# A change to a kernel

A Trainium2 kernel in raw Bass. Each change is traced through the code before it is run; then its result is given, and at the end why.

## The inputs

From the reference program:

~~~python
kernel_name = 'mk_audio_tower_d2_tok_audfeat256_r4_2e3963'
~~~

The reference program's inputs, by name, type and shape:

~~~text
x: float32 [128, 256, 64]
L0_tok_w: float32 [5, 1, 64]
L0_tok_b: float32 [64]
L0_tok_gamma: float32 [64]
L0_tok_beta: float32 [64]
L0_tok_alpha: float32 [64]
L0_attn_W: float32 [64, 64]
L0_ffn_Wq_pk: float32 [64, 512]
L0_ffn_pk_keys: float32 [2, 64, 8, 32]
L0_ffn_Wq: float32 [64, 512]
L0_ffn_keys_table: float32 [32768, 64]
L0_ffn_values_table: float32 [32768, 64]
L0_ffn_Wo: float32 [512, 64]
L1_attn_Wqkv: float32 [64, 192]
L1_attn_Wout: float32 [64, 64]
L1_attn_bout: float32 [64]
L1_attn_gamma: float32 [64]
L1_attn_beta: float32 [64]
L1_ffn_gamma: float32 [64]
L1_ffn_beta: float32 [64]
L1_ffn_Wr: float32 [64, 8]
L1_ffn_br: float32 [8]
L1_ffn_W1: float32 [8, 64, 128]
L1_ffn_b1: float32 [8, 128]
L1_ffn_W2: float32 [8, 128, 64]
L1_ffn_b2: float32 [8, 64]
~~~

## The kernel

This version passes the check below. Parts that the changes do not touch are left out, as marked.

~~~python
from contextlib import ExitStack
# ... lines 2 to 7 stand in the diff
ACT = mybir.ActivationFunctionType
AX = mybir.AxisListType
B, T_IN, C = 128, 256, 64
TAPS, STRIDE = 5, 2
T = T_IN // STRIDE
PAD_LOW = ((T - 1) * STRIDE + TAPS - T_IN) // 2
HEADS, SIDES, SUBKEYS, DKEY = 8, 2, 64, 32
GROUPS = SIDES * HEADS
TOPK = 16
KV = 2 * C
# ... lines 18 to 23 stand in the diff
_off = 0
for _r0, _rows in ((0, 1), (1, 1), (2, 1), (3, 1), (4, 1), (5, 3), (8, 8)):
    _w = TOPK // (_r0 + 1)
    SEGMENTS.append((_r0, _rows, _w, _off))
    _off += _rows * _w
CAND = _off
ROWS = {}
_at = 0
for _name, _n in (("conv_w", TAPS * C), ("conv_b", C), ("tok_gamma", C), ("tok_beta", C), ("tok_alpha", C),
                  ("bout", C), ("l1_gamma", C), ("l1_beta", C), ("ffn_gamma", C), ("ffn_beta", C),
                  ("br", E), ("b2", E * C)):
# ... lines 35 to 42 stand in the diff
    def sem(name):
        return ctx.enter_context(nc.semaphore(name))
    def psum(name, shape):
        return ctx.enter_context(nc.psum_tensor(name, shape, F32))
    row = sb("row_consts", [T, ROW_WORDS])
    ident = sb("ident", [128, 128])
# ... lines 49 to 55 stand in the diff
    score_w = sb("score_w", [C, GROUPS * SUBKEYS])
    wq_sb = sb("wq_sb", [C, HEADS * C])
    wo_sb = sb("wo_sb", [128, HEADS * C // 128, C])
    wqkv_sb = sb("wqkv_sb", [C, 3 * C])
    wout_sb = sb("wout_sb", [C, L1_HEADS, C])
    wr_sb = sb("wr_sb", [C, E])
    w1_sb = sb("w1_sb", [C, E, HID])
    b1_sb = sb("b1_sb", [HID, E])
    w2_sb = sb("w2_sb", [HID, E, C])
# ... lines 65 to 68 left out
    taps = sb("taps", [T, TAPS, C])
# ... lines 70 to 80 left out
    yn, neg_part = taps[:, 0, :], taps[:, 1, :]
# ... lines 82 to 89 left out
    top = sb("top", [T, SIDES, HEADS, TOPK])
    top_i = sb("top_i", [T, SIDES, HEADS, TOPK], U32)
    top_f = sb("top_f", [T, SIDES, HEADS, TOPK])
    sim_rest = sb("sim_rest", [T, GROUPS, SUBKEYS])
    cand = sb("cand", [T, HEADS, CAND])
    cand_rest = sb("cand_rest", [T, HEADS, CAND])
    cand_i = sb("cand_i", [T, HEADS, CAND])
# ... lines 97 to 104 stand in the diff
    fin_e = sb("fin_e", [T, HEADS, TOPK])
# ... lines 106 to 124 stand in the diff
    b_rstd0 = sb("b_rstd0", [T, 1])
    b_log = sb("b_log", [T, 1])
# ... lines 127 to 134 left out
    ek_t = sb("ek_t", [C, T])
    k_sum = sb("k_sum", [C, 1])
# ... lines 137 to 143 stand in the diff
    xn_t = sb("xn_t", [C, T])
    logit = sb("logit", [T, E])
# ... lines 146 to 150 left out
    gap_d = sb("gap_d", [T, 1])
    mix = sb("mix", [T, 2])
# ... lines 153 to 159 stand in the diff
    p_sim = psum("p_sim", [128, 1024])
    p_back = psum("p_back", [128, 512])
    p_x = psum("p_x", [128, 1024])
    p_y = psum("p_y", [128, 1024])
    consts_loaded = sem("consts_loaded")
    pool_consts = sem("pool_consts")
    pool_ones = sem("pool_ones")
# ... lines 167 to 185 left out
    sim_mm = sem("sim_mm")
    idx_ready = sem("idx_ready")
# ... lines 188 to 197 stand in the diff
    k_t_ready = sem("k_t_ready")
    s_mm = sem("s_mm")
# ... lines 200 to 231 left out
    y_mm = sem("y_mm")
    sums_free = sem("sums_free")
# ... lines 234 to 261 stand in the diff
            xb = x[b] if isinstance(b, int) else x[bass.ds(b, 1)].rearrange("o t c -> (o t) c")
            w = xwin[p]
# ... lines 264 to 268 left out
        def store(it, p):
            b = 2 * it + p
            ob = out[b] if isinstance(b, int) else out[bass.ds(b, 1)].rearrange("o t c -> (o t) c")
            sp.wait_ge(out_ready, b + 1)
# ... lines 273 to 275 left out
        sp.wait_ge(pool_ones, BUILT)
# ... lines 277 to 281 left out
        with sp.Fori(0, B // 2 - 2) as it:
# ... lines 283 to 286 left out
        for it in (B // 2 - 2, B // 2 - 1):
            for p in range(2):
                store(it, p)
        for p in range(2):
            sp.wait_ge(out_free[p], 16 * (B // 2 + 1))
    @block.gpsimd
    def _(pool):
        nc.gpsimd.memset(ident[:, :], 0.0).then_inc(pool_ones, 1)
        nc.gpsimd.memset(causal[:, :], 0.0).then_inc(pool_ones, 1)
        nc.gpsimd.memset(block8[:, :], 1.0).then_inc(pool_ones, 1)
# ... lines 297 to 302 stand in the diff
        nc.gpsimd.affine_select(out=causal[:, :], in_=causal[:, :], pattern=[[-1, T]], compare_op=ALU.is_ge,
                                fill=NEG, base=0, channel_multiplier=1).then_inc(pool_consts, 1)
        b8 = block8[:, :].rearrange("r (g j) -> r g j", g=L1_HEADS)
        nc.gpsimd.affine_select(out=b8, in_=b8, pattern=[[-8, L1_HEADS], [0, 8]], compare_op=ALU.is_ge,
                                fill=0.0, base=0, channel_multiplier=1).then_inc(pool_consts, 1)
# ... lines 308 to 325 stand in the diff
                        out=gath[p][:, h, k, :], out_offset=None, in_=table[:, :],
                        in_offset=bass.IndirectOffsetOnAxis(ap=idx[p][:, c:c + 1], axis=0),
                    ).then_inc(gathered[p][h], 16)
        with pool.Fori(0, B // 2) as it:
# ... lines 330 to 332 left out
    def _(dve):
        V = nc.vector
        V_sync = dve.drain
        def normalise(dst, src, mean, rstd):
            return V.tensor_scalar(dst, src, mean, rstd, ALU.subtract, ALU.mult)
        def newton(var, r0, tmp, dst):
            V.scalar_tensor_tensor(tmp[:, 0:1], r0[:, :], r0[:, 0:1], var[:, :], ALU.mult, ALU.mult)
            V_sync()
            V.tensor_scalar(tmp[:, 1:2], tmp[:, 0:1], -0.5, 1.5, ALU.mult, ALU.add)
            V_sync()
            V.tensor_tensor(dst[:, :], r0[:, :], tmp[:, 1:2], ALU.mult)
            V_sync()
        def front_var(src):
# ... lines 346 to 349 left out
            V.tensor_scalar(f_var[:, :], rowstat[:, 1:2], EPS, None, ALU.add).then_inc(f_var_ready, 1)
# ... lines 351 to 355 left out
        def back_var(src):
# ... lines 357 to 360 left out
            V.tensor_scalar(b_var[:, :], b_mv[:, 1:2], EPS, None, ALU.add).then_inc(b_var_ready, 1)
# ... lines 362 to 367 left out
        def conv(it, p):
            dve.wait_ge(x_loaded[p], 48 * it + 48)
            V.tensor_tensor(taps[:, :, :], xwin[p][:, :, :],
                            rc("conv_w").rearrange("t (k c) -> t k c", k=TAPS), ALU.mult).then_inc(conv_done, 1)
# ... lines 372 to 379 left out
        def deviation(it, p):
# ... lines 381 to 386 left out
            V.scalar_tensor_tensor(dev_sq[:, :], dev[:, :], dev[:, 0:1], rowstat[:, 1:2], ALU.mult,
                                   ALU.add).then_inc(dev_ready, 1)
        def variance(it, p):
            dve.wait_ge(var_ready, 2 * it + p + 1)
            V.tensor_scalar(f_var[:, :], p_front[:, 1:2], EPS_TOK, None, ALU.add).then_inc(f_var_ready, 1)
# ... lines 392 to 415 left out
        def tokens(it, p):
            for step in (conv, deviation, variance, prelu, norm1, add_attn0, norm2):
                step(it, p)
        def select(it, p, before):
            b = 2 * it + p
            hold(dve, sim_mm, b + 1)
            sim = p_sim[:, :].rearrange("t (g k) -> t g k", g=GROUPS)
            tops = top[:, :, :, :].rearrange("t s h k -> t (s h) k")
            tops_i = top_i[:, :, :, :].rearrange("t s h k -> t (s h) k")
            for g in range(GROUPS):
                V.max(tops[:, g, 0:8], sim[:, g, :])
            V_sync()
            for g in range(GROUPS):
                V.max_index(tops_i[:, g, 0:8], tops[:, g, 0:8], sim[:, g, :])
                V.match_replace(sim_rest[:, g, :], tops[:, g, 0:8], sim[:, g, :], NEG)
            V_sync()
            for g in range(GROUPS):
                V.max(tops[:, g, 8:16], sim_rest[:, g, :])
            V_sync()
            for g in range(GROUPS):
                V.max_index(tops_i[:, g, 8:16], tops[:, g, 8:16], sim_rest[:, g, :])
            V_sync()
            V.tensor_tensor(top_f[:, 0], top_i[:, 0], table_base[:, :, None].to_broadcast([T, HEADS, TOPK]),
                            ALU.add)
            V.tensor_scalar(top_f[:, 1], top_i[:, 1], float(SUBKEYS), None, ALU.mult)
            V_sync()
            for src, dst in ((top, cand), (top_f, cand_i)):
                for r0, n, w, off in SEGMENTS:
                    o = dst[:, :, off:off + n * w].rearrange("t h (r c) -> t h r c", r=n)
                    a = src[:, 0, :, r0:r0 + n, None].to_broadcast([T, HEADS, n, w])
                    c = src[:, 1, :, None, 0:w].to_broadcast([T, HEADS, n, w])
                    V.tensor_tensor(o, a, c, ALU.add)
            V_sync()
            for h in range(HEADS):
                V.max(fin[:, h, 0:8], cand[:, h, :])
            V_sync()
            for h in range(HEADS):
                V.max_index(pos_i[:, h, 0:8], fin[:, h, 0:8], cand[:, h, :])
                V.match_replace(cand_rest[:, h, :], fin[:, h, 0:8], cand[:, h, :], NEG)
            V_sync()
            for h in range(HEADS):
                V.max(fin[:, h, 8:16], cand_rest[:, h, :])
            V_sync()
            for h in range(HEADS):
                V.max_index(pos_i[:, h, 8:16], fin[:, h, 8:16], cand_rest[:, h, :])
            V_sync()
            V.tensor_copy(pos_f[:, :, :], pos_i[:, :, :])
# ... lines 463 to 494 stand in the diff
                variance(*ahead)
            dve.wait_ge(prob_ready, b + 1)
            V.reciprocal(row_inv[:, :], row_sum[:, :])
            V_sync()
# ... lines 499 to 505 stand in the diff
                norm1(*ahead)
            dve.wait_ge(wo_mm, b + 1)
# ... lines 508 to 528 stand in the diff
                            .to_broadcast([C, L1_HEADS, L1_HEADS, T // L1_HEADS]),
# ... lines 530 to 539 stand in the diff
            V.tensor_tensor(z[:, :], z[:, :], rc("l1_beta"), ALU.add)
            V_sync()
# ... lines 542 to 547 stand in the diff
            V.tensor_tensor(xn[:, :], xn[:, :], rc("ffn_gamma"), ALU.mult)
            V_sync()
            V.tensor_tensor(xn[:, :], xn[:, :], rc("ffn_beta"), ALU.add).then_inc(xn_ready, 1)
            dve.wait_ge(logit_mm, b + 1)
            V.tensor_tensor(logit[:, :], p_back[:, 192:192 + E], rc("br"), ALU.add)
# ... lines 553 to 556 left out
            V.tensor_tensor(gap[:, :], best[:, 1:2], best[:, 0:1], ALU.subtract).then_inc(gap_ready, 1)
# ... lines 558 to 561 left out
            V.tensor_scalar(gap_d[:, :], gap_e[:, :], 1.0, None, ALU.add)
# ... lines 563 to 565 left out
            V.tensor_tensor(mix[:, 1:2], mix[:, 0:1], gap_e[:, :], ALU.mult)
            V_sync()
            for j in range(2):
                V.tensor_scalar(pick[:, j, :], iota_e[:, :], best_f[:, j:j + 1], mix[:, j:j + 1],
                                ALU.is_equal, ALU.mult)
            V_sync()
            V.tensor_tensor(w_full[:, :], pick[:, 0, :], pick[:, 1, :], ALU.add)
            V_sync()
            dve.wait_ge(y_mm, b + 1)
            V.tensor_tensor(y_e[:, :, :], p_y[:, 0:512].rearrange("t (e c) -> t e c", e=E),
                            rc("b2").rearrange("t (e c) -> t e c", e=E), ALU.add).then_inc(sums_free, 1)
            V_sync()
            V.tensor_tensor(y_e[:, :, :], y_e[:, :, :], w_full[:, :, None].to_broadcast([T, E, C]), ALU.mult)
            V_sync()
            V.tensor_reduce(y_sum[:, :], y_e[:, :, :].rearrange("t e c -> t c e"), AX.X, ALU.add)
            V_sync()
            dve.wait_ge(out_free[p], 16 * it + 16)
            V.tensor_tensor(h_out[p][:, :], h3[:, :], y_sum[:, :], ALU.add).then_inc(out_ready, 1)
# ... lines 584 to 591 stand in the diff
        act.dma_start(w1_sb[:, :, :], w1).then_inc(consts_loaded, 16)
        act.dma_start(w2_sb[:, :, :], w2).then_inc(consts_loaded, 16)
        act.dma_start(b1_sb[:, :], b1_t).then_inc(consts_loaded, 16)
        A.preload_act_table_set("natural_log_exp_and_others")
        act.wait_ge(score_mm, 1)
        for c in range(2):
            last = A.copy(score_w[:, 512 * c:512 * c + 512], p_sim[0:C, 512 * c:512 * c + 512])
        last.then_inc(score_ready, 1)
        def root(var_sem, rstd_sem, count, var, log, rstd0):
            act.wait_ge(var_sem, count)
            A.activation(log[:, :], var[:, :], ACT.Ln)
            act.drain()
            A.activation(rstd0[:, :], log[:, :], ACT.Exp, scale=-0.5).then_inc(rstd_sem, 1)
        def queries(it, p):
            act.wait_ge(q_mm, 2 * it + p + 1)
            for c in range(2):
                last = A.activation(q_t[:, 4 * c:4 * c + 4, :].rearrange("d h t -> d (h t)"),
                                    p_x[0:C, 512 * c:512 * c + 512], ACT.Copy, scale=Q_SCALE)
            last.then_inc(q_ready, 1)
        def weigh(it, p, first, end):
            act.wait_ge(kv_w_ready, 2 * it + p + 1)
            for h in range(first, end):
                act.wait_ge(gathered[p][h], 16 * TOPK * it + 16 * TOPK)
                for k in range(TOPK):
                    last = A.activation(gath[p][:, h, k, :], gath[p][:, h, k, :], ACT.Copy,
                                        scale=kv_w[p][:, h, k:k + 1])
                last.then_inc(scaled, 1)
        def front_root(it, p, nth):
            root(f_var_ready, f_rstd_ready, 3 * (2 * it + p) + nth, f_var, f_log, f_rstd0)
        def gram_copies(it, p):
            act.wait_ge(gram_mm, 2 * it + p + 1)
            A.copy(gram[:, :], p_front[0:C, 256:320])
            A.copy(xh1_t[:, :], p_front[0:C, 128:256]).then_inc(gram_ready, 1)
        def attn_m_copy(it, p):
            act.wait_ge(attn_m_mm, 2 * it + p + 1)
            A.copy(attn_m[:, :], p_front[0:C, 320:384]).then_inc(attn_m_ready, 1)
        def xh2_copy(it, p):
            act.wait_ge(xh2_tr, 2 * it + p + 1)
            A.copy(xh2_t[p][:, :], p_front[0:C, 128:256]).then_inc(xh2_t_ready, 1)
        def tokens(it, p):
# ... lines 632 to 637 left out
        def select(it, p, before):
            if before is not None:
                queries(*before)
# ... lines 641 to 658 stand in the diff
            last.then_inc(k_t_ready, 1)
            act.wait_ge(neg_max_ready, b + 1)
            for h in range(HEADS):
                last = A.activation(prob[:, h, :], prob[:, h, :], ACT.Exp, bias=neg_max[:, h:h + 1],
                                    accum_out=row_sum[:, h:h + 1])
            last.then_inc(prob_ready, 1)
            if ahead is not None:
                front_root(*ahead, 1)
            act.wait_ge(prob_tr, b + 1)
            for c in range(2):
                last = A.copy(prob_t[:, 4 * c:4 * c + 4, :].rearrange("j h i -> j (h i)"),
                              p_x[:, 512 * c:512 * c + 512])
            last.then_inc(prob_t_ready, 1)
            if ahead is not None:
                front_root(*ahead, 2)
            act.wait_ge(attn_o_tr, b + 1)
            A.copy(attn_o_t[:, :, :].rearrange("d c t -> d (c t)"), p_y[:, 512:1024]).then_inc(attn_o_t_ready, 1)
# ... lines 676 to 687 stand in the diff
            A.activation(ek_t[:, :], p_back[0:C, 256:384], ACT.Exp, bias=neg_kmax[:, 0:1],
                         accum_out=k_sum[:, 0:1]).then_inc(ek_t_ready, 1)
            act.wait_ge(ek_tr, b + 1)
# ... lines 691 to 698 stand in the diff
            act.wait_ge(gap_ready, b + 1)
            A.activation(gap_e[:, :], gap[:, :], ACT.Exp).then_inc(gap_e_ready, 1)
            act.wait_ge(hid_mm, b + 1)
            for e in range(E):
# ... lines 703 to 715 stand in the diff
        last.then_inc(score_mm, 1)
        pe.wait_ge(score_ready, 1)
        def queries(it, p):
            for h in range(HEADS):
                last = M(p_x[0:C, T * h:T * h + T], wq_sb[:, C * h:C * h + C], xh2_t[p][:, :],
                         start=True, stop=True)
            last.then_inc(q_mm, 1)
        def sum_rows(it, p, first, end):
# ... lines 724 to 730 stand in the diff
                last.then_inc(kv_mm, 1)
        def mean(it, p):
            hold(pe, rowstats_ready, 2 * it + p + 1)
            M(p_front[:, 0:1], mean_w[:, :], rowstat[:, 0:1], start=True, stop=True).then_inc(mean_ready, 1)
        def variance(it, p):
            hold(pe, dev_ready, 2 * it + p + 1)
            M(p_front[:, 1:2], mean_w[:, :], dev_sq[:, :], start=True, stop=True).then_inc(var_ready, 1)
        def gram_product(it, p):
            hold(pe, xh1_ready, 2 * it + p + 1)
            TR(p_front[0:C, 128:256], xh1[:, :], ident[:, :])
            M(p_front[0:C, 256:320], xh1[:, :], xh1[:, :], start=True, stop=True).then_inc(gram_mm, 1)
        def attn_m_product(it, p):
            hold(pe, gram_ready, 2 * it + p + 1)
            M(p_front[0:C, 320:384], attn_w[:, :], gram[:, :], start=True, stop=True).then_inc(attn_m_mm, 1)
        def attn0_product(it, p):
            hold(pe, attn_m_ready, 2 * it + p + 1)
            M(p_front[:, 384:448], xh1_t[:, :], attn_m[:, :], start=True, stop=True).then_inc(attn0_mm, 1)
        def xh2_transpose(it, p):
            hold(pe, xh2_ready, 2 * it + p + 1)
            TR(p_front[0:C, 128:256], xh2[:, :], ident[:, :]).then_inc(xh2_tr, 1)
        def scores(it, p):
            hold(pe, xh2_t_ready, 2 * it + p + 1)
            for c in range(2):
                last = M(p_sim[:, 512 * c:512 * c + 512], xh2_t[p][:, :], score_w[:, 512 * c:512 * c + 512],
                         start=True, stop=True)
            last.then_inc(sim_mm, 1)
        def tokens(it, p):
            for step in (mean, variance, gram_product, attn_m_product, attn0_product, xh2_transpose, scores):
                step(it, p)
        def select(it, p, before):
# ... lines 761 to 772 stand in the diff
            last.then_inc(k_tr, 1)
            hold(pe, q_ready, b + 1)
            hold(pe, k_t_ready, b + 1)
# ... lines 776 to 781 stand in the diff
            hold(pe, prob_ready, b + 1)
            for h in range(HEADS):
                last = TR(p_x[:, T * h:T * h + T], prob[:, h, :], ident[:, :])
            last.then_inc(prob_tr, 1)
            hold(pe, prob_t_ready, b + 1)
            for h in range(HEADS):
                last = M(p_y[:, C * h:C * h + C], prob_t[:, h, :], kv[:, h, C:KV], start=True, stop=True)
            last.then_inc(attn_mm, 1)
            hold(pe, attn_o_ready, b + 1)
            for c in range(HEADS * C // 128):
                last = TR(p_y[:, 512 + T * c:512 + T * c + T], attn_o[:, 128 * c:128 * c + 128], ident[:, :])
            last.then_inc(attn_o_tr, 1)
            if ahead is not None:
                gram_product(*ahead)
            hold(pe, attn_o_t_ready, b + 1)
            n = HEADS * C // 128
# ... lines 798 to 803 stand in the diff
            TR(p_back[0:C, 64:192], xh3[:, :], ident[:, :]).then_inc(xh3_tr, 1)
            if ahead is not None:
                attn0_product(*ahead)
            hold(pe, xh3_t_ready, b + 1)
            M(p_back[:, 192:256], xh3_t[:, :], wqkv_sb[:, 0:C], start=True, stop=True)
# ... lines 809 to 827 stand in the diff
            TR(p_back[0:C, 64:192], xn[:, :], ident[:, :]).then_inc(xn_tr, 1)
            hold(pe, xn_t_ready, b + 1)
            M(p_back[:, 192:192 + E], xn_t[:, :], wr_sb[:, :], start=True, stop=True).then_inc(logit_mm, 1)
            for e in range(E):
                last = M(p_x[:, HID * e:HID * e + HID], w1_sb[:, e, :], xn_t[:, :], start=True, stop=True)
            last.then_inc(hid_mm, 1)
            hold(pe, hid_ready, b + 1)
# ... lines 835 to 841 stand in the diff
    import concourse.bacc as bacc
    from concourse.bass_utils import run_bass_kernel_spmd
    g = {k: np.asarray(v) for k, v in inputs.items()}
    spread = {"conv_w": g["L0_tok_w"], "conv_b": g["L0_tok_b"], "tok_gamma": g["L0_tok_gamma"],
              "tok_beta": g["L0_tok_beta"], "tok_alpha": g["L0_tok_alpha"], "bout": g["L1_attn_bout"],
              "l1_gamma": g["L1_attn_gamma"], "l1_beta": g["L1_attn_beta"], "ffn_gamma": g["L1_ffn_gamma"],
              "ffn_beta": g["L1_ffn_beta"], "br": g["L1_ffn_br"], "b2": g["L1_ffn_b2"]}
    rows = np.concatenate([spread[n].reshape(-1) for n in ROWS])
    arrays = {
        "x": g["x"],
        "rows": np.broadcast_to(rows[None, :], (T, ROW_WORDS)),
        "attn_w": g["L0_attn_W"],
        "wqpk_t": g["L0_ffn_Wq_pk"].reshape(C, GROUPS, DKEY).transpose(2, 1, 0),
        "keys_t": g["L0_ffn_pk_keys"].transpose(3, 0, 2, 1).reshape(DKEY, GROUPS, SUBKEYS),
        "wq": g["L0_ffn_Wq"],
        "table": np.concatenate([g["L0_ffn_keys_table"], g["L0_ffn_values_table"]], axis=1),
        "wo": g["L0_ffn_Wo"].reshape(-1, 128, C).transpose(1, 0, 2),
        "wqkv": g["L1_attn_Wqkv"],
        "wout": np.tile(g["L1_attn_Wout"].reshape(-1, C // L1_HEADS, C).transpose(1, 0, 2), (L1_HEADS, 1, 1)),
        "wr": g["L1_ffn_Wr"],
        "w1": g["L1_ffn_W1"].transpose(1, 0, 2),
# ... lines 863 to 868 stand in the diff
    out = nc.dram_tensor("out", (B, T, C), F32, kind="ExternalOutput").ap()
    build(nc, *args, out)
    r = run_bass_kernel_spmd(nc, [{f"in_{k}": v for k, v in arrays.items()}], core_ids=[0])
    return r.results[0]["out"]
~~~

## The check

Each version is built for the chip and then run in the instruction-level simulator with its race detector on. The run must end, and the outputs must be finite and agree with the reference within bounds. A version can fail by a data race, a semaphore race, a deadlock, NaN or inf, wrong values, a read of memory that it has not written, or a refusal by the build. The simulator fills memory that was never written with NaN and refuses most reads of bytes that still belong to an earlier tile.

## Change 1, to the kernel above

~~~diff
--- before.py
+++ after.py
@@ -2,6 +2,7 @@
 import concourse.bass as bass
 from concourse import mybir
 F32 = mybir.dt.float32
+BF16 = mybir.dt.bfloat16
 U32 = mybir.dt.uint32
 I32 = mybir.dt.int32
 ALU = mybir.AluOpType
@@ -18,6 +19,11 @@
 E, HID = 8, 128
 L1_HEADS = 8
 NEG = -3.0e38
+GATHERED = HEADS - 1
+DENSE = HEADS - 1
+CHUNKS = SUBKEYS * SUBKEYS // 128
+PER_GROUP = 2
+GROUPS_D = CHUNKS // PER_GROUP
 EPS_TOK, EPS = 1e-3, 1e-5
 Q_SCALE = C ** -0.5
 SEGMENTS = []
@@ -35,8 +41,8 @@
     ROWS[_name] = (_at, _at + _n)
     _at += _n
 ROW_WORDS = _at
-N_CONST_DMAS = 12
-def build(nc, x, rows, w_mask_src, wqpk_t, keys_t, wq, table, wo, wqkv, wout, wr, w1, b1_t, w2, out):
+N_CONST_DMAS = 13
+def build(nc, x, rows, w_mask_src, wqpk_t, keys_t, wq, table, wo, wqkv, wout, wr, w1, b1_t, w2, dense_t, out):
     ctx = ExitStack()
     def sb(name, shape, dt=F32):
         return ctx.enter_context(nc.sbuf_tensor(name, shape, dt))
@@ -49,7 +55,12 @@
     mean_w = sb("mean_w", [128, 128])
     causal = sb("causal", [T, T])
     block8 = sb("block8", [C, C])
-    iota_cand = sb("iota_cand", [T, CAND])
+    iota_k = sb("iota_k", [T, SUBKEYS])
+    iota_cand = iota_k[:, 0:CAND]
+    ident_bf = sb("ident_bf", [128, 128], BF16)
+    pair_sel = sb("pair_sel", [128, CHUNKS, 128], BF16)
+    dense_sb = sb("dense_sb", [128, CHUNKS, KV])
+    rank_val = sb("rank_val", [T, SIDES, TOPK], BF16)
     iota_e = sb("iota_e", [T, E])
     table_base = sb("table_base", [T, HEADS])
     attn_w = sb("attn_w", [C, C])
@@ -97,8 +108,14 @@
     fin = sb("fin", [T, HEADS, TOPK])
     pos_i = sb("pos_i", [T, HEADS, TOPK], U32)
     pos_f = sb("pos_f", [T, HEADS, TOPK])
-    HH = HEADS // 4
-    onehot = sb("onehot", [T, HH, TOPK, CAND])
+    onehot_mem = sb("onehot_mem", [T, TOPK * SUBKEYS])
+    onehot = onehot_mem[:, 0:TOPK * CAND].rearrange("t (k c) -> t k c", k=TOPK)
+    rank_hot = onehot_mem[:, :].bitcast(BF16).rearrange("t (r s i) -> t r s i", r=TOPK, s=SIDES)
+    cand_last = sb("cand_last", [T, CAND])
+    chosen = sb("chosen", [T, CAND])
+    below = taps[:, 2:4, :]
+    dense_mov = sb("dense_mov", [128, 4, T], BF16)
+    dense_inv = [sb(f"dense_inv{p}", [T, 1]) for p in range(2)]
     idx_f = sb("idx_f", [T, HEADS, TOPK])
     idx = [sb(f"idx{p}", [T, HEADS * TOPK], I32) for p in range(2)]
     fin_d = sb("fin_d", [T, HEADS, TOPK])
@@ -106,19 +123,25 @@
     fin_s = sb("fin_s", [T, HEADS])
     fin_r = sb("fin_r", [T, HEADS])
     kv_w = [sb(f"kv_w{p}", [T, HEADS, TOPK]) for p in range(2)]
-    gath = [sb(f"gath{p}", [T, HEADS, TOPK, KV]) for p in range(2)]
+    gath = [sb(f"gath{p}", [T, GATHERED, TOPK, KV]) for p in range(2)]
     wqpk_sb = gath[1][0:DKEY, 0, 0:8, :].rearrange("d k c -> d (k c)").rearrange("d (g c) -> d g c", g=GROUPS)
     keys_sb = gath[1][0:DKEY, 1, 0:8, :].rearrange("d k c -> d (k c)").rearrange("d (g c) -> d g c", g=GROUPS)
-    q_t = sb("q_t", [C, HEADS, T])
     kv = sb("kv", [T, HEADS, KV])
-    k_t = sb("k_t", [C, HEADS, T])
     prob = sb("prob", [T, HEADS, T])
+    q_t = prob[0:C, :, :]
+    attn_mem = sb("attn_mem", [T, 2 * HEADS * C])
+    k_t = attn_mem[0:C, :].rearrange("d (h t) -> d h t", h=HEADS)
+    rest = attn_mem[:, HEADS * C:HEADS * C + T]
     neg_max = sb("neg_max", [T, HEADS])
     row_sum = sb("row_sum", [T, HEADS])
     row_inv = sb("row_inv", [T, HEADS])
     prob_t = sim_rest[:, :, :].rearrange("t g k -> t (g k)").rearrange("t (h i) -> t h i", h=HEADS)
-    attn_o = sb("attn_o", [T, HEADS * C])
-    attn_o_t = sb("attn_o_t", [128, HEADS * C // 128, T])
+    attn_o = attn_mem[:, 0:HEADS * C]
+    attn_o_t = attn_mem[:, HEADS * C:].rearrange("d (c t) -> d c t", t=T)
+    dense_e = [sim_rest[:, 4 * g:4 * g + 4, :].rearrange("p a b -> p (a b)").rearrange("p (l t) -> p l t", t=T)
+               for g in range(2)]
+    dense_w = [sim_rest[:, 4 * g + 8:4 * g + 12, :].rearrange("p a b -> p (a b)").rearrange("p (l t) -> p l t", t=T)
+               for g in range(2)]
     b_stats6 = sb("b_stats6", [T, 6])
     b_mv = sb("b_mv", [T, 2])
     b_var = sb("b_var", [T, 1])
@@ -137,7 +160,7 @@
     k_inv = sb("k_inv", [C, 1])
     ek = sb("ek", [T, C])
     l1_a = sb("l1_a", [C, C])
-    l1_x = k_t[:, :, :].rearrange("d h t -> d (h t)").rearrange("d (j h m) -> d j h m", j=L1_HEADS, h=L1_HEADS)
+    l1_x = prob[0:C, :, :].rearrange("d h t -> d (h t)").rearrange("d (j h m) -> d j h m", j=L1_HEADS, h=L1_HEADS)
     z = sb("z", [T, C])
     h3 = sb("h3", [T, C])
     xn = sb("xn", [T, C])
@@ -153,7 +176,7 @@
     pick = sb("pick", [T, 2, E])
     w_full = sb("w_full", [T, E])
     hid = prob
-    y_e = attn_o[:, :].rearrange("t (e c) -> t e c", e=E)
+    y_e = attn_o.rearrange("t (e c) -> t e c", e=E)
     y_sum = sb("y_sum", [T, C])
     h_out = [sb(f"h_out{p}", [T, C]) for p in range(2)]
     p_front = psum("p_front", [128, 512])
@@ -188,10 +211,16 @@
     fin_d_ready = sem("fin_d_ready")
     fin_e_ready = sem("fin_e_ready")
     kv_w_ready = sem("kv_w_ready")
-    gathered = [[sem(f"gathered{p}_{h}") for h in range(HEADS)] for p in range(2)]
+    gathered = [[sem(f"gathered{p}_{h}") for h in range(GATHERED)] for p in range(2)]
     scaled = sem("scaled")
     kv_mm = sem("kv_mm")
     kv_ready = sem("kv_ready")
+    ranks_ready = sem("ranks_ready")
+    ranks_tr = sem("ranks_tr")
+    dense_mov_ready = sem("dense_mov_ready")
+    pair_mm = sem("pair_mm")
+    dense_e_ready = sem("dense_e_ready")
+    dense_w_ready = sem("dense_w_ready")
     q_mm = sem("q_mm")
     q_ready = sem("q_ready")
     k_tr = sem("k_tr")
@@ -234,28 +263,31 @@
     out_ready = sem("out_ready")
     out_free = [sem(f"out_free{p}") for p in range(2)]
     waits_passed = sem("waits_passed")
-    BUILT = 6
+    BUILT = 7
+    POOL_CONSTS = 12
     def hold(eng, s, value):
         eng.wait_ge(s, value)
         eng.sem_inc(waits_passed, 1)
-    EARLY = 7
-    def over_batches(eng, tokens, select, back):
+    EARLY = 6
+    def over_batches(eng, tokens, select, dense_start, dense, back):
         tokens(0, 0)
         select(0, 0, None)
+        dense_start(0, 0)
+        dense(0, 0, 0, GROUPS_D)
         tokens(0, 1)
         with eng.Fori(0, B // 2 - 1) as it:
             for p in range(2):
                 select(it + (p + 1) // 2, 1 - p, (it, p))
-                back(it, p, (it + 1, p))
+                back(it, p, (it + (p + 1) // 2, 1 - p), (it + 1, p))
         select(B // 2 - 1, 1, (B // 2 - 1, 0))
-        back(B // 2 - 1, 0, None)
-        back(B // 2 - 1, 1, None)
+        back(B // 2 - 1, 0, (B // 2 - 1, 1), None)
+        back(B // 2 - 1, 1, None, None)
     block = ctx.enter_context(nc.Block())
     @block.sync
     def _(sp):
         for dst, src in ((row[:, :], rows), (attn_w[:, :], w_mask_src), (wqpk_sb[:, :, :], wqpk_t),
                          (keys_sb[:, :, :], keys_t), (wq_sb[:, :], wq), (wo_sb[:, :, :], wo),
-                         (wqkv_sb[:, :], wqkv), (wout_sb[:, :, :], wout), (wr_sb[:, :], wr)):
+                         (wqkv_sb[:, :], wqkv), (wout_sb[:, :, :], wout), (wr_sb[:, :], wr), (dense_sb[:, :, :], dense_t)):
             sp.dma_start(dst, src).then_inc(consts_loaded, 16)
         def load_window(it, p):
             b = 2 * it + p
@@ -297,6 +329,7 @@
         nc.gpsimd.memset(mean_w[:, :], 1.0 / 128).then_inc(pool_ones, 1)
         for p in range(2):
             nc.gpsimd.memset(xwin[p][:, :, :].rearrange("t k c -> t (k c)"), 0.0).then_inc(pool_ones, 1)
+        nc.gpsimd.memset(pair_sel[:, :, :].rearrange("k c m -> k (c m)"), 1.0).then_inc(pool_ones, 1)
         pool.wait_ge(pool_ones, BUILT)
         nc.gpsimd.affine_select(out=ident[:, :], in_=ident[:, :], pattern=[[-1, 128]], compare_op=ALU.not_equal,
                                 fill=1.0, base=0, channel_multiplier=1).then_inc(pool_consts, 1)
@@ -308,18 +341,31 @@
         pool.wait_ge(pool_consts, 3)
         nc.gpsimd.affine_select(out=b8, in_=b8, pattern=[[8, L1_HEADS], [0, 8]], compare_op=ALU.is_ge,
                                 fill=0.0, base=7, channel_multiplier=-1).then_inc(pool_consts, 1)
-        nc.gpsimd.iota(iota_cand[:, :], pattern=[[1, CAND]], base=0, channel_multiplier=0,
+        nc.gpsimd.iota(iota_k[:, :], pattern=[[1, SUBKEYS]], base=0, channel_multiplier=0,
                        allow_small_or_imprecise_dtypes=True).then_inc(pool_consts, 1)
         nc.gpsimd.iota(iota_e[:, :], pattern=[[1, E]], base=0, channel_multiplier=0,
                        allow_small_or_imprecise_dtypes=True).then_inc(pool_consts, 1)
         nc.gpsimd.iota(table_base[:, :], pattern=[[SUBKEYS * SUBKEYS, HEADS]], base=0, channel_multiplier=0,
                        allow_small_or_imprecise_dtypes=True).then_inc(pool_consts, 1)
+        nc.gpsimd.iota(rank_val[:, 1, :], pattern=[[-1, TOPK]], base=SUBKEYS, channel_multiplier=0,
+                       allow_small_or_imprecise_dtypes=True).then_inc(pool_consts, 1)
+        nc.gpsimd.tensor_copy(ident_bf[:, :], ident[:, :]).then_inc(pool_consts, 1)
+        top_half = pair_sel[0:SUBKEYS, :, :].rearrange("k c (l i) -> k (c l) i", l=2)
+        pool.wait_ge(pool_consts, 9)
+        nc.gpsimd.affine_select(out=top_half, in_=top_half, pattern=[[0, 2 * CHUNKS], [-1, SUBKEYS]],
+                                compare_op=ALU.is_equal, fill=0.0, base=0, channel_multiplier=1
+                                ).then_inc(pool_consts, 1)
+        low_half = pair_sel[SUBKEYS:128, :, :].rearrange("k c (l i) -> k (c l) i", l=2)
+        pool.wait_ge(pool_consts, 10)
+        nc.gpsimd.affine_select(out=low_half, in_=low_half, pattern=[[-1, 2 * CHUNKS], [0, SUBKEYS]],
+                                compare_op=ALU.is_equal, fill=0.0, base=0, channel_multiplier=1
+                                ).then_inc(pool_consts, 1)
         pool.wait_ge(consts_loaded, 16 * N_CONST_DMAS)
         nc.gpsimd.affine_select(out=attn_w[:, :], in_=attn_w[:, :], pattern=[[1, C]], compare_op=ALU.is_gt,
                                 fill=0.0, base=0, channel_multiplier=-1).then_inc(pool_consts, 1)
         def gather(it, p):
             hold(pool, idx_ready, 2 * it + p + 1)
-            for h in range(HEADS):
+            for h in range(GATHERED):
                 for k in range(TOPK):
                     c = h * TOPK + k
                     nc.gpsimd.indirect_dma_start(
@@ -463,32 +509,68 @@
             V.tensor_tensor(fin_d[:, :, :], fin[:, :, :], fin[:, :, 0:1].to_broadcast([T, HEADS, TOPK]),
                             ALU.subtract).then_inc(fin_d_ready, 1)
             V_sync()
-            for c in range(0, HEADS, HH):
-                V.tensor_tensor(onehot[:, :, :, :],
-                                iota_cand[:, None, None, :].to_broadcast([T, HH, TOPK, CAND]),
-                                pos_f[:, c:c + HH, :, None].to_broadcast([T, HH, TOPK, CAND]), ALU.is_equal)
+            for h in range(GATHERED):
+                V.tensor_tensor(onehot, iota_cand[:, None, :].to_broadcast([T, TOPK, CAND]),
+                                pos_f[:, h, :, None].to_broadcast([T, TOPK, CAND]), ALU.is_equal)
                 V_sync()
-                V.tensor_tensor(onehot[:, :, :, :], onehot[:, :, :, :],
-                                cand_i[:, c:c + HH, None, :].to_broadcast([T, HH, TOPK, CAND]), ALU.mult)
+                V.tensor_tensor(onehot, onehot, cand_i[:, h, None, :].to_broadcast([T, TOPK, CAND]), ALU.mult)
                 V_sync()
-                V.tensor_reduce(idx_f[:, c:c + HH, :], onehot[:, :, :, :], AX.X, ALU.add)
+                V.tensor_reduce(idx_f[:, h, :], onehot, AX.X, ALU.add)
                 V_sync()
-            V.tensor_copy(idx[p][:, :], idx_f[:, :, :].rearrange("t h k -> t (h k)")).then_inc(idx_ready, 1)
+            V.tensor_copy(idx[p][:, 0:GATHERED * TOPK],
+                          idx_f[:, 0:GATHERED, :].rearrange("t h k -> t (h k)")).then_inc(idx_ready, 1)
+            V.match_replace(cand_last[:, :], fin[:, DENSE, 8:16], cand_rest[:, DENSE, :], NEG)
+            V.tensor_tensor(below, sim.rearrange("t (s h) k -> t s h k", s=SIDES)[:, :, DENSE, :],
+                            top[:, :, DENSE, 0:1].to_broadcast([T, SIDES, SUBKEYS]), ALU.subtract)
+            V.tensor_tensor(rank_hot, iota_k[:, None, None, :].to_broadcast([T, TOPK, SIDES, SUBKEYS]),
+                            top_i[:, :, DENSE, :].rearrange("t s r -> t r s")[:, :, :, None]
+                            .to_broadcast([T, TOPK, SIDES, SUBKEYS]), ALU.is_equal)
+            V_sync()
+            V.tensor_scalar(chosen[:, :], cand_last[:, :], NEG, None, ALU.is_equal)
+            V_sync()
+            with nc.allow_low_precision(reason="counts of 16 at most"):
+                for r0, n, w, off in SEGMENTS:
+                    V.tensor_reduce(rank_val[:, 0, r0:r0 + n],
+                                    chosen[:, off:off + n * w].rearrange("t (r c) -> t r c", r=n), AX.X, ALU.add)
+            V_sync()
+            V.tensor_tensor(rank_hot, rank_hot,
+                            rank_val[:, :, :].rearrange("t s r -> t r s")[:, :, :, None]
+                            .to_broadcast([T, TOPK, SIDES, SUBKEYS]), ALU.mult).then_inc(ranks_ready, 1)
             dve.wait_ge(fin_e_ready, b + 1)
             V.tensor_reduce(fin_s[:, :], fin_e[:, :, :], AX.X, ALU.add)
             V_sync()
             V.reciprocal(fin_r[:, :], fin_s[:, :])
             V_sync()
+            V.tensor_copy(dense_inv[p][:, :], fin_r[:, DENSE:DENSE + 1])
             V.tensor_tensor(kv_w[p][:, :, :], fin_e[:, :, :],
                             fin_r[:, :, None].to_broadcast([T, HEADS, TOPK]), ALU.mult).then_inc(kv_w_ready, 1)
             V_sync()
-        def back(it, p, ahead):
+        def dense_start(it, p):
+            dve.wait_ge(ranks_tr, 2 * it + p + 1)
+            V.tensor_copy(dense_mov[:, 0, :], p_back[:, 128:256])
+            V.tensor_copy(dense_mov[:, 1, :], p_back[:, 0:128])
+            V_sync()
+            V.tensor_tensor(rest, p_back[:, 0:128], dense_mov[:, 1, :], ALU.subtract)
+            V_sync()
+            V.tensor_copy(dense_mov[:, 2, :], rest)
+            V_sync()
+            V.tensor_tensor(dense_mov[:, 3, :], rest, dense_mov[:, 2, :], ALU.subtract).then_inc(dense_mov_ready, 1)
+        def dense(it, p, first, end):
+            for g in range(first, end):
+                dve.wait_ge(dense_e_ready, GROUPS_D * (2 * it + p) + g + 1)
+                V.scalar_tensor_tensor(
+                    dense_w[g % 2],
+                    p_sim[:, 512 * (g % 2):512 * (g % 2) + 512].rearrange("p (l d t) -> p l d t", d=2, t=T)[:, :, 0, :],
+                    float(SUBKEYS), dense_e[g % 2], ALU.is_gt, ALU.mult).then_inc(dense_w_ready, 1)
+        def back(it, p, following, ahead):
             b = 2 * it + p
             dve.wait_ge(s_mm, b + 1)
             V.tensor_tensor(prob[:, :, :], p_y[:, :].rearrange("t (h j) -> t h j", h=HEADS),
                             causal[:, None, :].to_broadcast([T, HEADS, T]), ALU.add)
             V_sync()
             V.tensor_reduce(neg_max[:, :], prob[:, :, :], AX.X, ALU.max, negate=True).then_inc(neg_max_ready, 1)
+            if following is not None:
+                dense_start(*following)
             if ahead is not None:
                 conv(*ahead)
                 deviation(*ahead)
@@ -499,7 +581,7 @@
             if ahead is not None:
                 prelu(*ahead)
             dve.wait_ge(attn_mm, b + 1)
-            V.tensor_tensor(attn_o[:, :].rearrange("t (h d) -> t h d", h=HEADS),
+            V.tensor_tensor(attn_o.rearrange("t (h d) -> t h d", h=HEADS),
                             p_y[:, 0:512].rearrange("t (h d) -> t h d", h=HEADS),
                             row_inv[:, :, None].to_broadcast([T, HEADS, C]), ALU.mult).then_inc(attn_o_ready, 1)
             if ahead is not None:
@@ -508,21 +590,29 @@
             V.tensor_tensor(h2[:, :], h1[p][:, :], p_back[:, 0:C], ALU.add)
             V_sync()
             back_var(h2[:, :])
+            if following is not None:
+                dense(*following, 0, 2)
             back_norm(xh3[:, :], h2[:, :], 4 * b + 1)
             dve.sem_inc(xh3_ready, 1)
             if ahead is not None:
                 add_attn0(*ahead)
+            if following is not None:
+                dense(*following, 2, 4)
             dve.wait_ge(qkv_mm, b + 1)
             V.tensor_reduce(neg_kmax[:, :], p_back[0:C, 256:384], AX.X, ALU.max, negate=True
                             ).then_inc(neg_kmax_ready, 1)
             if ahead is not None:
                 norm2(*ahead)
+            if following is not None:
+                dense(*following, 4, 6)
             dve.wait_ge(ek_t_ready, b + 1)
             V.reciprocal(k_inv[:, :], k_sum[:, :])
             V_sync()
             dve.wait_ge(l1_a_mm, b + 1)
             V.scalar_tensor_tensor(l1_a[:, :], p_back[0:C, 128:192], k_inv[:, 0:1], block8[:, :], ALU.mult,
                                    ALU.mult).then_inc(l1_a_ready, 1)
+            if following is not None:
+                dense(*following, 6, 8)
             dve.wait_ge(l1_o_mm, b + 1)
             V.tensor_tensor(l1_x[:, :, :, :],
                             p_back[0:C, 256:384].rearrange("d (m j) -> d j m", j=L1_HEADS)[:, :, None, :]
@@ -530,10 +620,14 @@
                             block8[:, :].rearrange("d (h e) -> d h e", e=C // L1_HEADS)[:, None, :, 0:1]
                             .to_broadcast([C, L1_HEADS, L1_HEADS, T // L1_HEADS]), ALU.mult
                             ).then_inc(l1_x_ready, 1)
+            if following is not None:
+                dense(*following, 8, 12)
             dve.wait_ge(l1_mm, b + 1)
             V.tensor_tensor(z[:, :], p_back[:, 0:C], rc("bout"), ALU.add)
             V_sync()
             back_var(z[:, :])
+            if following is not None:
+                dense(*following, 12, 14)
             back_norm(z[:, :], z[:, :], 4 * b + 2)
             V.tensor_tensor(z[:, :], z[:, :], rc("l1_gamma"), ALU.mult)
             V_sync()
@@ -542,6 +636,8 @@
             V.tensor_tensor(h3[:, :], h2[:, :], z[:, :], ALU.add)
             V_sync()
             back_var(h3[:, :])
+            if following is not None:
+                dense(*following, 14, 16)
             back_norm(xn[:, :], h3[:, :], 4 * b + 3)
             back_var(xn[:, :])
             back_norm(xn[:, :], xn[:, :], 4 * b + 4)
@@ -584,8 +680,8 @@
             V_sync()
         dve.sem_inc(sums_free, 1)
         dve.wait_ge(consts_loaded, 16 * N_CONST_DMAS)
-        dve.wait_ge(pool_consts, 8)
-        over_batches(dve, tokens, select, back)
+        dve.wait_ge(pool_consts, POOL_CONSTS)
+        over_batches(dve, tokens, select, dense_start, dense, back)
     @block.scalar
     def _(act):
         A = nc.scalar
@@ -641,18 +737,29 @@
                 weigh(*before, 0, EARLY)
             act.wait_ge(fin_d_ready, 2 * it + p + 1)
             A.activation(fin_e[:, :, :], fin_d[:, :, :], ACT.Exp).then_inc(fin_e_ready, 1)
-        def back(it, p, ahead):
+        def dense_start(it, p):
+            pass
+        def dense(it, p, first, end):
+            for g in range(first, end):
+                act.wait_ge(pair_mm, GROUPS_D * (2 * it + p) + g + 1)
+                A.activation(
+                    dense_e[g % 2],
+                    p_sim[:, 512 * (g % 2):512 * (g % 2) + 512].rearrange("p (l d t) -> p l d t", d=2, t=T)[:, :, 1, :],
+                    ACT.Exp).then_inc(dense_e_ready, 1)
+        def back(it, p, following, ahead):
             b = 2 * it + p
             last_batch = isinstance(b, int) and b == B - 1
             if last_batch:
                 queries(it, p)
-            weigh(it, p, 0 if last_batch else EARLY, HEADS)
-            act.wait_ge(kv_mm, HEADS * b + HEADS)
-            for c in range(2):
-                last = A.copy(kv[:, 4 * c:4 * c + 4, :].rearrange("t h d -> t (h d)"),
-                              p_y[:, 512 * c:512 * c + 512])
-            last.then_inc(kv_ready, 1)
+            weigh(it, p, 0 if last_batch else EARLY, GATHERED)
+            act.wait_ge(kv_mm, GATHERED * b + GATHERED)
+            A.copy(kv[:, 0:4, :].rearrange("t h d -> t (h d)"), p_y[:, 0:512])
+            A.copy(kv[:, 4:GATHERED, :].rearrange("t h d -> t (h d)"), p_y[:, 512:KV * GATHERED])
+            A.activation(kv[:, DENSE, :], p_y[:, KV * DENSE:KV * HEADS], ACT.Copy,
+                         scale=dense_inv[p][:, 0:1]).then_inc(kv_ready, 1)
             act.wait_ge(k_tr, b + 1)
+            if last_batch:
+                act.wait_ge(out_ready, b)
             for c in range(2):
                 last = A.copy(k_t[:, 4 * c:4 * c + 4, :].rearrange("d h t -> d (h t)"),
                               p_x[0:C, 512 * c:512 * c + 512])
@@ -676,12 +783,16 @@
             if ahead is not None:
                 gram_copies(*ahead)
             root(b_var_ready, b_rstd_ready, 4 * b + 1, b_var, b_log, b_rstd0)
+            if following is not None:
+                dense(*following, 0, 2)
             if ahead is not None:
                 attn_m_copy(*ahead)
             act.wait_ge(xh3_tr, b + 1)
             A.copy(xh3_t[:, :], p_back[0:C, 64:192]).then_inc(xh3_t_ready, 1)
             if ahead is not None:
                 front_root(*ahead, 3)
+            if following is not None:
+                dense(*following, 2, 4)
             act.wait_ge(neg_kmax_ready, b + 1)
             A.activation(l1_q[:, :], p_back[:, 192:256], ACT.Copy, scale=Q_SCALE)
             A.copy(l1_v_t[:, :], p_back[0:C, 384:512])
@@ -691,8 +802,14 @@
             A.copy(ek[:, :], p_back[:, 64:128]).then_inc(ek_ready, 1)
             if ahead is not None:
                 xh2_copy(*ahead)
+            if following is not None:
+                dense(*following, 4, 12)
             root(b_var_ready, b_rstd_ready, 4 * b + 2, b_var, b_log, b_rstd0)
+            if following is not None:
+                dense(*following, 12, 14)
             root(b_var_ready, b_rstd_ready, 4 * b + 3, b_var, b_log, b_rstd0)
+            if following is not None:
+                dense(*following, 14, 16)
             root(b_var_ready, b_rstd_ready, 4 * b + 4, b_var, b_log, b_rstd0)
             act.wait_ge(xn_tr, b + 1)
             A.copy(xn_t[:, :], p_back[0:C, 64:192]).then_inc(xn_t_ready, 1)
@@ -703,13 +820,13 @@
                 last = A.activation(hid[:, e, :], p_x[:, HID * e:HID * e + HID], ACT.Gelu, bias=b1_sb[:, e:e + 1])
             last.then_inc(hid_ready, 1)
             A.preload_act_table_set("natural_log_exp_and_others")
-        over_batches(act, tokens, select, back)
+        over_batches(act, tokens, select, dense_start, dense, back)
     @block.tensor
     def _(pe):
         M = nc.tensor.matmul
         TR = nc.tensor.transpose
         pe.wait_ge(consts_loaded, 16 * N_CONST_DMAS)
-        pe.wait_ge(pool_consts, 8)
+        pe.wait_ge(pool_consts, POOL_CONSTS)
         for g in range(GROUPS):
             last = M(p_sim[0:C, SUBKEYS * g:SUBKEYS * g + SUBKEYS], wqpk_sb[:, g, :], keys_sb[:, g, :],
                      start=True, stop=True)
@@ -724,7 +841,7 @@
             if first == 0:
                 hold(pe, sums_free, 2 * it + p + 1)
             for h in range(first, end):
-                hold(pe, scaled, HEADS * (2 * it + p) + h + 1)
+                hold(pe, scaled, GATHERED * (2 * it + p) + h + 1)
                 for k in range(TOPK):
                     last = M(p_y[:, KV * h:KV * h + KV], ident[:, :], gath[p][:, h, k, :],
                              start=(k == 0), stop=(k == TOPK - 1))
@@ -761,12 +878,46 @@
             if before is not None:
                 queries(*before)
                 sum_rows(*before, 0, EARLY)
-        def back(it, p, ahead):
+        def dense_start(it, p):
+            hold(pe, ranks_ready, 2 * it + p + 1)
+            TR(p_back[:, 0:128], below.rearrange("t s i -> t (s i)"), ident[:, :])
+            for r in range(TOPK):
+                last = M(p_back[:, 128:256], rank_hot[:, r, :, :].rearrange("t s i -> t (s i)"), ident_bf[:, :],
+                         start=(r == 0), stop=(r == TOPK - 1))
+            last.then_inc(ranks_tr, 1)
+        def pair_sums(it, p, g):
+            if g == 0:
+                hold(pe, dense_mov_ready, 2 * it + p + 1)
+            if g >= 2:
+                hold(pe, dense_w_ready, GROUPS_D * (2 * it + p) + g - 1)
+            for l in range(PER_GROUP):
+                sel = pair_sel[:, PER_GROUP * g + l, :]
+                at = 512 * (g % 2) + 256 * l
+                M(p_sim[:, at:at + 256], sel, dense_mov[:, 0:2, :].rearrange("p a t -> p (a t)"),
+                  start=True, stop=False, skip_group_check=True)
+                M(p_sim[:, at + 128:at + 256], sel, dense_mov[:, 2, :], start=False, stop=False,
+                  skip_group_check=True)
+                last = M(p_sim[:, at + 128:at + 256], sel, dense_mov[:, 3, :], start=False, stop=True,
+                         skip_group_check=True)
+            last.then_inc(pair_mm, 1)
+        def dense_product(it, p, g):
+            hold(pe, dense_w_ready, GROUPS_D * (2 * it + p) + g + 1)
+            for l in range(PER_GROUP):
+                c = PER_GROUP * g + l
+                M(p_y[:, KV * DENSE:KV * HEADS], dense_w[g % 2][:, l, :], dense_sb[:, c, :],
+                  start=(c == 0), stop=(c == CHUNKS - 1))
+        def dense(it, p, first, end):
+            for g in range(first, end):
+                pair_sums(it, p, g)
+                if g > first:
+                    dense_product(it, p, g - 1)
+            dense_product(it, p, end - 1)
+        def back(it, p, following, ahead):
             b = 2 * it + p
             last_batch = isinstance(b, int) and b == B - 1
             if last_batch:
                 queries(it, p)
-            sum_rows(it, p, 0 if last_batch else EARLY, HEADS)
+            sum_rows(it, p, 0 if last_batch else EARLY, GATHERED)
             hold(pe, kv_ready, b + 1)
             for h in range(HEADS):
                 last = TR(p_x[0:C, T * h:T * h + T], kv[:, h, 0:C], ident[:, :])
@@ -776,6 +927,8 @@
             for h in range(HEADS):
                 last = M(p_y[:, T * h:T * h + T], q_t[:, h, :], k_t[:, h, :], start=True, stop=True)
             last.then_inc(s_mm, 1)
+            if following is not None:
+                dense_start(*following)
             if ahead is not None:
                 mean(*ahead)
                 variance(*ahead)
@@ -798,6 +951,8 @@
             for c in range(n):
                 last = M(p_back[:, 0:C], attn_o_t[:, c, :], wo_sb[:, c, :], start=(c == 0), stop=(c == n - 1))
             last.then_inc(wo_mm, 1)
+            if following is not None:
+                dense(*following, 0, 2)
             if ahead is not None:
                 attn_m_product(*ahead)
             hold(pe, xh3_ready, b + 1)
@@ -809,19 +964,27 @@
             M(p_back[0:C, 256:384], wqkv_sb[:, C:2 * C], xh3_t[:, :], start=True, stop=True)
             M(p_back[0:C, 384:512], wqkv_sb[:, 2 * C:3 * C], xh3_t[:, :], start=True, stop=True
               ).then_inc(qkv_mm, 1)
+            if following is not None:
+                dense(*following, 2, 4)
             hold(pe, ek_t_ready, b + 1)
             TR(p_back[:, 64:128], ek_t[:, :], ident[0:C, 0:C]).then_inc(ek_tr, 1)
             if ahead is not None:
                 xh2_transpose(*ahead)
+            if following is not None:
+                dense(*following, 4, 6)
             hold(pe, ek_ready, b + 1)
             M(p_back[0:C, 128:192], ek[:, :], l1_q[:, :], start=True, stop=True).then_inc(l1_a_mm, 1)
             hold(pe, l1_a_ready, b + 1)
             M(p_back[0:C, 256:384], l1_a[:, :], l1_v_t[:, :], start=True, stop=True).then_inc(l1_o_mm, 1)
+            if following is not None:
+                dense(*following, 6, 8)
             hold(pe, l1_x_ready, b + 1)
             for j in range(L1_HEADS):
                 last = M(p_back[:, 0:C], l1_x[:, j, :, :].rearrange("d h m -> d (h m)"), wout_sb[:, j, :],
                          start=(j == 0), stop=(j == L1_HEADS - 1))
             last.then_inc(l1_mm, 1)
+            if following is not None:
+                dense(*following, 8, 16)
             if ahead is not None:
                 scores(*ahead)
             hold(pe, xn_ready, b + 1)
@@ -835,7 +998,7 @@
             for e in range(E):
                 last = M(p_y[:, C * e:C * e + C], hid[:, e, :], w2_sb[:, e, :], start=True, stop=True)
             last.then_inc(y_mm, 1)
-        over_batches(pe, tokens, select, back)
+        over_batches(pe, tokens, select, dense_start, dense, back)
     ctx.close()
 def kernel(**inputs):
     import numpy as np
@@ -863,6 +1026,8 @@
         "b1_t": g["L1_ffn_b1"].transpose(1, 0),
         "w2": g["L1_ffn_W2"].transpose(1, 0, 2),
     }
+    last_head = slice(DENSE * SUBKEYS * SUBKEYS, HEADS * SUBKEYS * SUBKEYS)
+    arrays["dense_t"] = arrays["table"][last_head].reshape(CHUNKS, 128, KV).transpose(1, 0, 2)
     arrays = {k: np.ascontiguousarray(v) for k, v in arrays.items()}
     nc = bacc.Bacc("TRN2", target_bir_lowering=False, num_devices=1)
     args = [nc.dram_tensor(f"in_{k}", v.shape, F32, kind="ExternalInput").ap() for k, v in arrays.items()]
~~~

### Trace

1. Hunks in order.
   - Constants: BF16, GATHERED=DENSE=7, CHUNKS=32, GROUPS_D=16, `N_CONST_DMAS = 13`, and a `dense_t` argument.
   - New SBUF: iota_k, ident_bf, pair_sel, dense_sb, rank_val, onehot_mem, cand_last, chosen, dense_mov, dense_inv. `below` aliases taps.
   - gath loses a head. q_t and l1_x move into prob. k_t, attn_o, attn_o_t and `rest` share attn_mem. dense_e and dense_w sit in sim_rest.
   - Six semaphores are added; gathered has 7 per parity; BUILT=7, POOL_CONSTS=12, EARLY=6. `back` gains `following`.
   - Pool builds pair_sel and rank_val. DVE, ACT and PE gain dense steps using p_back, p_sim and p_y. The host adds `dense_t`.

2. Do the constant counts agree? SP issues 10 DMAs and ACT 3, so 13. Pool memsets are ident, causal, block8, mean_w, two xwin and pair_sel: 7. pool_consts runs ident 1, causal 2, block8 3 and 4, three iotas 7, rank_val 8, ident_bf 9, top_half 10, low_half 11, attn_w 12. The waits for 9 and 10 each cover every increment issued so far. `ident_bf` copies ident after the wait for 3. Counts match.

3. Space per partition. Removed: onehot 6400, iota_cand 200, q_t 4096, k_t 4096, attn_o 2048, attn_o_t 2048, gath 16384, in all 35272. Added: 256+256+8192+16384+64+4096+200+200+1024+8+4096 = 34776. The footprint shrinks.

4. Does the dense index match the gathered one? Gathered: `top_f[:, 1]` is i1*64 and `top_f[:, 0]` is i0 plus the base. In pair_sel, top_half keeps k==i and low_half keeps k'==2c+l, with the channel counted from the slice's first partition (that counting is not printed; taken as meant). Output row m of chunk c is mov[s0, m%64] + mov[s1, 2c+m//64], table row 128c+m = i1*64+i0. `reshape(CHUNKS, 128, KV).transpose(1, 0, 2)` agrees, and dense_t is the last dict entry, as in the signature.

5. Is the selection right? Side 0 carries the number of chosen candidates in rank row r0, side 1 carries 64-r1. `is_gt 64` holds iff r1 < count. An absent side gives at most 64 or 16, never above 64. Segments give 16+8+5+4+3+6+8=50 = CAND, within iota_k's 64. `chosen` compares with NEG after both match_replace passes, with a drain between. Values up to 64 are exact in bf16. `below` is at most 0, so Exp stays finite; three bf16 parts carry the fp32 mantissa.

6. PSUM bits in pair_sums. g=0, l=0: start over 0:256 of bank 0, then 128:256 adds two parts. l=1 starts at 256 and clears the bank's bits, but l=0 is finished and data stays. The Trainium skill says `first_mm` clears bits, not data. The 0:128 part never has `stop`; the page says last_mm has no effect, and `skip_group_check=True` is on each.

7. p_y[:, 896:1024], bank 1. It accumulates c=0..31 across back(b). Between c=0 and c=31, does another matmul start in bank 1? `wo` uses p_back, and gram work uses p_front. y_mm comes after dense(8,16) and uses 0:512. sum_rows(following) then starts at 512, 640 and 768: bits cleared, dense data kept. ACT copies 0:512, 512:896, and scales 896:1024 by dense_inv[p]. That value is written before the kv_w_ready increment ACT waits on. The first dense_product follows `hold(pe, attn_o_t_ready, b + 1)`, so ACT has left bank 1.

8. Rings. g=2: pair_sums holds dense_w_ready 16b+1, meaning group 0 was consumed from p_sim bank 0, with ACT's read before it through dense_e_ready. dense_w[0] is rewritten by DVE after dense_e_ready for g=2, after pair_mm of g=2, issued after dense_product(0). Matmuls complete in program order on TensorE. A middle trip g=8 crosses calls: dense(6,8) ended with product(7), so the same order holds. Last g=15: product(15) holds dense_w 16b+16 before `scores(*ahead)` overwrites p_sim. ACT reads a bank before DVE reads it, not together.

9. p_back. PE's dense_start writes 0:256 after s_mm. Were old readers done? DVE's logit read of b-1 precedes sums_free, held in sum_rows; ACT's xn_t copy precedes hid_ready. DVE's dense_start reads precede attn_o_ready, which PE holds before the wo matmuls. Ordered.

10. Aliases in SBUF.
    - q_t in prob: ACT writes after q_mm, which follows PE's reads of hid. DVE's softmax write waits s_mm.
    - l1_x in prob: written after l1_o_mm, past prob_tr; ACT's hid comes after hid_mm, past l1_mm.
    - k_t over y_e of b-1: ACT waited fin_d_ready for b+1, which DVE gives after back(b-1). The last batch has no such select; `act.wait_ge(out_ready, b)` with b=127 closes it.
    - `rest`: after s_mm, and before attn_o_ready, which leads to attn_o_t.
    - `below` in taps: DVE waits ranks_tr before conv(ahead). Tap users in left-out lines come after conv in the printed step order.
    - sim_rest: ACT's dense_e follows pair_mm, past attn_mm's read of prob_t; the next select holds sim_mm, past product(15).
    - rank_hot on onehot_mem: 16*2*64 bf16 = 4096 bytes, exact. PE's read ends before ranks_tr.

11. Could the orders deadlock? Groups 0,1: DVE increments b_var_ready, ACT roots and then exponentiates, PE is past wo_mm. 2,3: PE past qkv_mm needs only ACT after front_root 3, whose variance came in add_attn0. 4,5: DVE norm2 gives xh2_ready, PE transposes, ACT copies and then serves 4..11. 6,7: after l1_a_ready and l1_o_mm. 8..11: DVE right after l1_x_ready, PE after l1_mm. 12,13: ACT's root 4b+2 needs b_var, signalled before DVE's dense(12,14). 14,15: same with 4b+3. No cycle. The prologue runs 0..15 alone, with all engines aligned.

12. Engine legality. scalar_tensor_tensor has one PSUM input. Pool touches SBUF only. The added matmuls pair bf16 with bf16, and fp32 with fp32; their moving widths are at most 256. The bf16 tensor_reduce is inside allow_low_precision. scaled and kv_mm use 7b counts on both sides. Drains or waits stand between dependent DVE operations.

13. No fault is found. The riskiest access is the dense sum left in p_y 896:1024 through other starts in its bank; sum_rows' columns ending at 896 and bits-only clearing close it. What remains is how the builder takes the unstopped group and the slice-relative affine_select. The forecast is a pass.

Verdict before the run: it passes the check (chance of passing: 80 in 100).

### Result

The version passed the check.

## Why change 1 passed

A near version failed with a data race:

~~~text
RaceCondition: Serialization hazard (Pool instruction with Q7 core 4 reading SBUF partitions 64-79 then Pool instruction with Q7 core 0 reading SBUF partitions 64-79): the earlier instruction is Pool instruction #21 and engine Pool is only synchronized with Pool instructions through #15 when the current instruction issues; two Q7 cores both reading, or both writing, the same 16 SBUF partitions at the same time can corrupt data and hang the Pool engine (seen on trn2 hardware). Make the Pool engine wait for the earlier instruction's completion before it issues the current one.
Earlier instruction:
[cut]
~~~

From that version to this one:

~~~diff
--- before.py
+++ after.py
@@ -9,5 +9,5 @@
 ACT = mybir.ActivationFunctionType
 AX = mybir.AxisListType
-B, T_IN, C = 8, 256, 64
+B, T_IN, C = 128, 256, 64
 TAPS, STRIDE = 5, 2
 T = T_IN // STRIDE
@@ -352,8 +352,10 @@
         nc.gpsimd.tensor_copy(ident_bf[:, :], ident[:, :]).then_inc(pool_consts, 1)
         top_half = pair_sel[0:SUBKEYS, :, :].rearrange("k c (l i) -> k (c l) i", l=2)
+        pool.wait_ge(pool_consts, 9)
         nc.gpsimd.affine_select(out=top_half, in_=top_half, pattern=[[0, 2 * CHUNKS], [-1, SUBKEYS]],
                                 compare_op=ALU.is_equal, fill=0.0, base=0, channel_multiplier=1
                                 ).then_inc(pool_consts, 1)
         low_half = pair_sel[SUBKEYS:128, :, :].rearrange("k c (l i) -> k (c l) i", l=2)
+        pool.wait_ge(pool_consts, 10)
         nc.gpsimd.affine_select(out=low_half, in_=low_half, pattern=[[-1, 2 * CHUNKS], [0, SUBKEYS]],
                                 compare_op=ALU.is_equal, fill=0.0, base=0, channel_multiplier=1
@@ -1010,5 +1012,5 @@
     rows = np.concatenate([spread[n].reshape(-1) for n in ROWS])
     arrays = {
-        "x": g["x"][:8],
+        "x": g["x"],
         "rows": np.broadcast_to(rows[None, :], (T, ROW_WORDS)),
         "attn_w": g["L0_attn_W"],
~~~

The easiest place to break is the Pool setup sequence. `low_half = pair_sel[SUBKEYS:128, :, :]` starts at partition 64. Pool cores are counted from the operand's start, so its core 0 handles partitions 64-79. In `tensor_copy(ident_bf[:, :], ident[:, :])`, which starts at 0, core 4 reads those same partitions.

The message supplies the deciding rule: two cores both reading, or both writing, the same 16 partitions must be separated by a wait for completion. The buffers differ, so no data dependence is needed. The Trainium skill adds that consecutive Pool instructions are no barrier between cores.

The near version lacked `pool.wait_ge(pool_consts, 9)` and `pool.wait_ge(pool_consts, 10)`. The listing of the pair is cut, but in the printed Pool code after the wait for 3 only the copy and the low_half select fit the named cores and partitions. The last earlier wait, for 3, ends with the first b8 select. The second b8 select, three iotas, the rank_val iota and the copy follow, six instructions, matching #15 to #21. top_half covers partitions 0-63 and does not reach core 4.

The copy makes the ninth increment, so the wait for 9 already separates this pair; the wait for 10 also orders low_half after top_half. Either wait kept alone is not run.

On a chip. No chip run of this version is shown, and a pass in the simulator leaves that open.

The trace in hindsight. Right outcome, but the main Pool risk was closed only by counting. Step 2 decided that part: "The waits for 9 and 10 each cover every increment issued so far" is correct, nine and then ten increments. It never says why completion matters, namely a core 0 and a core 4 on partitions 64-79. Step 13 names the p_y sum as riskiest instead. 

The byte sums 35272 and 34776, the 13 DMAs and the ring counts recount correctly. Steps 10 and 11 rest partly on left-out lines of the norm and token helpers, and step 4 assumed how the channel is counted. The simulator pass settles the doubts about the unstopped group and slice-relative affine_select for the builder and simulator only.

To carry over. To carry over, when a Pool compute instruction is added on a slice starting above partition 0: map its cores from that start and check that a completion wait or an explicit drain separates it from every earlier Pool instruction in which a different core does the same (both reading, or both writing) on the same 16 partitions, even in another buffer.
